# A change to a kernel

A Trainium2 kernel in Tile for eight cores. Each change is traced through the code before it is run; then its result is given, and at the end why.

## The inputs

From the reference program:

~~~python
kernel_name = 'mk_adj_resnorm_d1_adj_r2_6009de'
_drawn_inputs = setup_float32
def setup_float32(seed: int=0):
    np.random.seed(seed)
    _w = jnp.asarray
    def _rec_inputs():
        import jax
        import jax.numpy as jnp
        _gk = jax.random.key(0)
        x = -0.0005207 + 1.001 * jax.random.normal(jax.random.fold_in(_gk, 1), (3327, 128), jnp.float32)
        _a = jax.random.bernoulli(jax.random.fold_in(_gk, 2), 0.00240457, (3327, 3327))
        _a = jnp.logical_or(_a, jnp.eye(3327, dtype=bool))
        _af = _a.astype(jnp.float32)
        _af = _af * jax.random.uniform(jax.random.fold_in(_gk, 3), (3327, 3327), jnp.float32, 0.05, 1)
        adj = _af
        return (x, adj)
    x, adj = _rec_inputs()
    def _L0_gnn_setup():
        import jax, jax.numpy as jnp
        import numpy as np
        D_IN = 128
        D_ATTN = 64
        STEPS = 2
        TOP_P = 0.9
        TAU = 1.0
        LN_EPS = 1e-05
        N_NODES = 4096
        def _top_p_attention(X, W1, W2, W3):
            q = X @ W1.T @ W2.T
            k = X @ W3.T
            logits = q @ k.T / TAU
            probs = jax.nn.softmax(logits, axis=-1)
            idx = jnp.argsort(-probs, axis=-1)
            sp = jnp.take_along_axis(probs, idx, axis=-1)
            cs = jnp.cumsum(sp, axis=-1)
            keep_sorted = cs - sp < TOP_P
            rows = jnp.arange(probs.shape[0])[:, None]
            mask = jnp.zeros(probs.shape, dtype=bool).at[rows, idx].set(keep_sorted)
            A = probs * mask
            return A / jnp.maximum(A.sum(-1, keepdims=True), 1e-12)
        key = jax.random.key(0)
        ks = jax.random.split(key, 8)
        N, d, da, steps = (N_NODES, D_IN, D_ATTN, STEPS)
        X = jax.random.normal(ks[0], (N, d), dtype=jnp.float32)
        S = jax.random.uniform(ks[1], (N, N), dtype=jnp.float32)
        W1 = jax.random.normal(ks[2], (da, d), dtype=jnp.float32) / np.sqrt(d)
        W2 = jax.random.normal(ks[3], (da, da), dtype=jnp.float32) / np.sqrt(da)
        W3 = jax.random.normal(ks[4], (da, d), dtype=jnp.float32) / np.sqrt(d)
        U1 = jax.random.normal(ks[5], (steps, d, d), dtype=jnp.float32) / np.sqrt(d)
        U2 = jax.random.normal(ks[6], (steps, d, d), dtype=jnp.float32) / np.sqrt(d)
        ln_g = jnp.ones((d,), dtype=jnp.float32)
        ln_b = jnp.zeros((d,), dtype=jnp.float32)
        return {'X': X, 'S': S, 'W1': W1, 'W2': W2, 'W3': W3, 'U1': U1, 'U2': U2, 'ln_g': ln_g, 'ln_b': ln_b}
    _L0_gnn_all = _L0_gnn_setup()
    _L0_gnn_in = {k: v for k, v in _L0_gnn_all.items() if k in ('W1', 'W2', 'W3', 'U1', 'U2', 'ln_g', 'ln_b')}
    del _L0_gnn_all
    return {'x': x, 'adj': adj, 'L0_gnn_W1': _L0_gnn_in['W1'], 'L0_gnn_W2': _L0_gnn_in['W2'], 'L0_gnn_W3': _L0_gnn_in['W3'], 'L0_gnn_U1': _L0_gnn_in['U1'], 'L0_gnn_U2': _L0_gnn_in['U2'], 'L0_gnn_ln_g': _L0_gnn_in['ln_g'], 'L0_gnn_ln_b': _L0_gnn_in['ln_b']}
def setup_float32(seed=0):
    import zlib
    import numpy as np
    out = dict(_drawn_inputs(seed))
    spreads = {'L0_gnn_ln_g': (1.0, 0.2), 'L0_gnn_ln_b': (0.0, 0.1)}
    factors = {}
    for name, (base, spread) in spreads.items():
        noise = np.random.default_rng([zlib.crc32(name.encode()), seed]).standard_normal(out[name].shape)
        drawn = base * np.exp(spread * noise) if base else spread * noise
        out[name] = jnp.asarray(drawn.astype(out[name].dtype))
    for name, factor in factors.items():
        out[name] = (out[name] * factor).astype(out[name].dtype)
    return out
def setup_inputs():
    return {k: jnp.asarray(v).astype(jnp.bfloat16) for k, v in setup_float32(0).items()}
~~~

## The kernel

This version passes the check below. Parts that the changes do not touch are left out, as marked.

~~~python
from contextlib import ExitStack
import concourse.bass as bass
import concourse.tile as tile
from concourse import mybir
from concourse.masks import make_identity, make_upper_triangular
F32 = mybir.dt.float32
BF16 = mybir.dt.bfloat16
F16 = mybir.dt.float16
I32 = mybir.dt.int32
ALU = mybir.AluOpType
ACTF = mybir.ActivationFunctionType
AX = mybir.AxisListType
ENG = mybir.EngineType
N = 3327
R = 416
NP = 3328
CW = 208
BITS = 10
HBITS = 9
LOG_LO = -10.43
LOG_SPAN = 10.5
LO_VAL = 2.954e-05
SLACK = 0.0085
AUG = 256.0
# ... lines 25 to 37 left out
ITILES = [(384, 32), (0, 128), (128, 128), (256, 128)]
def input_shard_spec():
    return {}
def kernel(tc, ins, outs):
    nc = tc.nc
    x, adj = ins["x"], ins["adj"]
    W1, W2, W3 = ins["L0_gnn_W1"], ins["L0_gnn_W2"], ins["L0_gnn_W3"]
# ... lines 45 to 47 left out
    with ExitStack() as st:
        cp = st.enter_context(tc.tile_pool(name="const", bufs=1))
        wk = st.enter_context(tc.tile_pool(name="work", bufs=5))
        sm = st.enter_context(tc.tile_pool(name="small", bufs=4))
        psA = st.enter_context(tc.tile_pool(name="psA", bufs=2, space=bass.MemoryType.PSUM))
        psH = st.enter_context(tc.tile_pool(name="psH", bufs=1, space=bass.MemoryType.PSUM))
        psB = st.enter_context(tc.tile_pool(name="psB", bufs=2, space=bass.MemoryType.PSUM))
        def ct(name, shape, dt=BF16):
            return cp.tile(shape, dt, name=name)
        def big():
            return psA.tile([128, 2, 512], F32, name="big")
        def hbig():
            return psH.tile([128, 2, 512], F32, name="hbig")
        def bank():
            return psB.tile([128, 512], F32, name="acc")
        def one(ap):
            return ap.rearrange("p (o r) -> p o r", o=1)
        why = "rank in 0..7 gives 0..2911"
        XT = ct("XT", [128, NP])
        W1s = ct("W1s", [64, 128])
# ... lines 68 to 98 stand in the diff
        nc.gpsimd.memset(xo[:, 1:4, 129:130], 0.0)
        nc.gpsimd.memset(xo[0:32, 0, 129:130], 0.0)
        identH = ct("identH", [128, 128], F16)
        nc.gpsimd.tensor_copy(identH[:], ident[:])
        identF = ct("identF", [128, 128], F32)
# ... lines 104 to 108 left out
        cand = ct("cand", [128, 4, 16, 8], F32)
        nmx = ct("nmx", [128, 4, 4], F32)
        zz = ct("zz", [128, 4, 4], F32)
        nc.gpsimd.memset(cand[:, 0], 0.0)
        nc.gpsimd.memset(nmx[:, 0], 0.0)
        nc.gpsimd.memset(zz[:, 0], 1.0)
        qaug = [ct("qaug0", [128, 4, 67], F16), ct("qaug1", [128, 4, 67], F16)]
        zero1 = ct("zero1", [1, 512])
        nc.gpsimd.memset(zero1[:], 0.0)
        xg1 = ct("xg1", [128, 26, 130])
# ... lines 119 to 173 stand in the diff
            o = b + 384 - 32 * (c % 4)
            nc.sync.dma_start_transpose(out=rTl[:, c:c + 1, :], in_=adj[bass.ds(base, R), o:o + 128])
        U1T = ct("U1T", [128, 256])
        U2T = ct("U2T", [128, 256])
# ... lines 178 to 207 left out
        nc.gpsimd.memset(qaug[0][32:64, 0, :], 0.0)
        for a in (kL[0][:], kL[1][:], kT[1][:].rearrange("p c l -> p (c l)")):
            nc.gpsimd.memset(a[64:128, :], 0.0)
            nc.gpsimd.memset(a[64:67, :], -wstep)
            nc.gpsimd.memset(a[64:66, :], AUG)
# ... lines 213 to 219 stand in the diff
        nc.gpsimd.memset(payM[:, :, :, 129:130], 0.0)
        nc.gpsimd.memset(payL[:, :, 128:129], 1.0)
        nc.gpsimd.memset(payL[:, :, 129:130], 0.0)
        kTl = ct("kTl", [64, R], F16)
        XAT = [ct("XAT0", [128, 512]), ct("XAT1", [128, 512])]
        XFT = [ct("XFT0", [128, 512]), ct("XFT1", [128, 512])]
        for a in XAT + XFT:
            nc.gpsimd.memset(a[:, R:], 0.0)
        for c in range(7):
            b = BASES[c]
            nc.gpsimd.dma_start(xg1[:, 3 * c:3 * c + 3, 0:128], x[b:b + 384, :].rearrange("(s p) d -> p s d", p=128))
        b = BASES[7]
        nc.gpsimd.dma_start(xg1[1:128, 21, 0:128], x[b + 1:b + 128, :])
        nc.gpsimd.dma_start(xg1[:, 22:24, 0:128], x[b + 128:b + 384, :].rearrange("(s p) d -> p s d", p=128))
        nc.gpsimd.dma_start(xg1[0:128, 24, 0:128], x[0:1664, :].rearrange("(c l) d -> c l d", l=R)[:, 384:416, :])
        nc.gpsimd.dma_start(xg1[0:96, 25, 0:128], x[1664:2912, :].rearrange("(c l) d -> c l d", l=R)[:, 384:416, :])
        nc.gpsimd.dma_start(xg1[96:128, 25, 0:128], x[N - 32:N, :])
        junkV = [ct(f"junkV{i}", [128, 128], BF16) for i in range(4)]
        junkA = ct("junkA", [128, 2, R], BF16)
        junkH = ct("junkH", [128, 4 * R], BF16)
        cexp = ct("cexp", [128, 4, 16, 8], F32)
        Eh = ct("Eh", [128, 4, R], F32)
        EhT = ct("EhT", [128, 26, 64], F16)
        amh = ct("amh", [128, 26, 64], F16)
        negm = ct("negm", [128, 4], F32)
        nbt = ct("nbt", [128, 4], F32)
        Tz = ct("Tz", [128, 4], F32)
        nbp = ct("nbp", [128, 4], F32)
        nbk = ct("nbk", [128, 4], F32)
        lof = ct("lof", [128, 4], F32)
        tcl = ct("tcl", [128, 4], F32)
# ... lines 251 to 273 left out
        def logits(dst, rows, lhs, kc, c):
            last = c == 7
            nc.tensor.matmul(dst, lhs, kc, start=True, stop=not last)
            if last:
                nc.tensor.matmul(dst[:, 0:1], ones1[:, 0:rows], neg1[:], start=False, stop=True)
# ... lines 279 to 283 left out
        def dens(accs, floor):
            accM, accL = accs
            d = sm.tile([128, 4], F32, name="d")
            for h, a in enumerate(accs):
                nc.vector.tensor_scalar(d[:, 2 * h:2 * h + 2], a[:, 0:260].rearrange("p (t f) -> p t f", t=2)[:, :, 128], floor, None, op0=ALU.max)
            nc.vector.reciprocal(d[:], d[:])
            return d, [accM[0:32, 0:128], accM[:, 130:258], accL[:, 0:128], accL[:, 130:258]]
        def accumulate(acc, s, lhs, rhs):
            for i, (o, m) in enumerate(ITILES):
                nc.tensor.matmul(acc[i], lhs(o), rhs, start=False, stop=(s == 25 and i % 2 == 1))
        def diffuse(n, xs, own):
            accM, accL, acc = acc_tiles(zrow[n], (bank(), bank()))
# ... lines 296 to 311 stand in the diff
                nc.vector.tensor_tensor(dz[:], negm[:, gs].unsqueeze(2).broadcast_to([128, k, 4]), nmx[:, gs, :], op=ALU.subtract)
                return dz
            def zsum(gs, k, dz):
                nc.vector.tensor_tensor(dz[:], dz[:], zz[:, gs, :], op=ALU.mult)
# ... lines 316 to 423 stand in the diff
                for i, (o, m) in enumerate(ITILES):
                    nc.tensor.matmul(pt[0:67, 0, o:o + m], qaug[n][0:m, i, :], identH[0:m, 0:m], start=True, stop=True)
                nc.scalar.copy(q[64:67, :], pt[64:67, 0, 0:R])
                nc.vector.scalar_tensor_tensor(brk[:, 0, :], lof[:], -SLACK, negm[:], op0=ALU.add, op1=ALU.add)
                nc.vector.tensor_tensor(flagB[:], flag[:], valid[:], op=ALU.mult)
# ... lines 429 to 443 left out
        def main_pass(n, xs, banks):
            state, tiles = {}, {}
            def front(sp):
                pl = big()
                for h in range(2):
                    nc.tensor.matmul(pl[:, h, 0:R], slot_k(n, 2 * sp + h), qT[n][:], start=True, stop=True)
# ... lines 450 to 459 stand in the diff
                if sp == 0:
                    accM, accL, state["acc"] = acc_tiles(zero1, banks())
                    state["banks"] = (accM, accL)
# ... lines 463 to 469 stand in the diff
                nc.vector.tensor_tensor(d[:], d[:], keepf[:], op=ALU.mult)
            for i, (o, m) in enumerate(ITILES):
                if i < 2:
                    nc.vector.tensor_scalar(pay(i), acc[i], d[0:m, i:i + 1], None, op0=ALU.mult)
                else:
                    nc.scalar.activation(pay(i), acc[i], ACTF.Copy, scale=d[0:m, i:i + 1])
        def hard_rows(n, xs, proj, fill, mid, post, ph=None):
            for t in range(4):
                nc.vector.tensor_scalar(Pt[:, t, :], iota1[:].rearrange("p a b -> p (a b)"), rkf[:, t:t + 1], None, op0=ALU.is_equal)
            ph = hbig() if ph is None else ph
# ... lines 480 to 497 left out
            code = sm.tile([128, 2], F32, name="code")
# ... lines 499 to 502 left out
            pi = sm.tile([128, 1], I32, name="pih")
# ... lines 504 to 506 left out
            for k in range(HBITS):
                fd = sm.tile([128, 1], F16, name="fdh")
                nc.vector.scalar_tensor_tensor(junkH[:], ef, pi[:].bitcast(F32), ef, op0=ALU.is_gt, op1=ALU.mult, accum_out=fd[:])
                if k + 1 == HBITS:
                    fill(k)
                nc.tensor.matmul(ph[:, 0, 16 + k:17 + k], J[:], fd[:], start=True, stop=True)
# ... lines 513 to 520 stand in the diff
                        nc.tensor.transpose(pT[0:64, 0, o:o + m], Pt[0:m, t, 0:64], identH[0:m, 0:m])
                    nc.scalar.copy(PT[:, 0:R], pT[0:64, 0, 0:R])
                if k in (5, 6):
# ... lines 524 to 529 left out
                bw = sm.tile([128, 1], F32, name="bwh")
                nc.vector.tensor_scalar(bw[:], ph[:, 0, 16 + k:17 + k], th[:], Wt[:, k:k + 1], op0=ALU.is_ge, op1=ALU.mult)
                mid(k)
                pi = sm.tile([128, 1], I32, name="pih")
# ... lines 534 to 537 left out
            nc.tensor.matmul(ph[:, 1, 64:128], onesH[:], dg[:], start=True, stop=True)
            fill(HBITS)
            nc.vector.tensor_copy(thr[:], ph[:, 1, 64:128])
            pieces = ((0, 7, nc.vector), (7, 14, nc.vector), (14, 20, nc.vector), (20, 26, nc.gpsimd))
# ... lines 542 to 552 stand in the diff
            nc.vector.reciprocal(d[:], d[:])
            nc.tensor.matmul(ph[0:64, 1, 192:320], xht[:], proj, start=True, stop=True)
            nc.vector.tensor_scalar(hrow[:], ph[0:64, 1, 192:320], d[:], None, op0=ALU.mult)
        def scatter_rows(dst):
# ... lines 557 to 565 left out
        def pay(w):
            return lambda i: (payM[:, w, i - 1, 0:128] if i else payL[:, w, 0:128])
        def nothing(k=0):
            pass
# ... lines 570 to 591 stand in the diff
        cnt = count()
        with tc.If(cnt > 0):
            for i, (o, m) in enumerate(ITILES):
                nc.vector.tensor_scalar(pay(0)(i), pay(0)(i), keepf[0:m, i:i + 1], None, op0=ALU.mult)
            with tc.For_i(0, 7, 1):
                hard_rows(0, xs1, ident[:], nothing, nothing, nothing)
# ... lines 598 to 604 stand in the diff
            with tc.collective(replica_groups=groups, shared_outs=[kT[1][0:64], gM[:], gL[:]], sems=3) as cc:
                s0, s1, s2 = cc.sems
                cc.remote_dma_broadcast_einops(kT[1][0:64], kTl[:], remote_sem=s0, repeat="R p f -> S p R f")
                cc.remote_dma_broadcast_einops(gM[:], payM[:].rearrange("p w s f -> p (w s f)"), remote_sem=s1, repeat="R p f -> S p R f")
                cc.remote_dma_broadcast_einops(gL[:], payL[:].rearrange("p w f -> p (w f)"), remote_sem=s2, repeat="R p f -> S p R f")
                cc.wait_inc(s0, 16, acquire=[kT[1][0:64]])
                cc.wait_inc(s1, 16, acquire=[gM[:]])
                cc.wait_inc(s2, 16, acquire=[gL[:]])
        xb = ct("xb", [128, 4, 128], F32)
# ... lines 614 to 621 stand in the diff
        gv = gL[:].rearrange("p (g r) (w f) -> p g r w f", r=4, w=2)
        for r in range(4):
            for g in range(2):
                nc.gpsimd.tensor_copy(xl2[32 * r:32 * r + 32, g, :, :], gv[:, g, r, :, :])
        for w in range(2):
            nc.gpsimd.memset(gM[0:1, 7, 390 * w:390 * w + 130], 0.0)
        def xs2(w):
            def f(s):
                if s < 24:
                    o = 390 * w + 130 * (s % 3)
                    return gM[:, s // 3, o:o + 130]
                return xl2[:, s - 24, w, :]
            return f
        rowsF = ct("rowsF", [128, 4, 128])
        rowsA = ct("rowsA", [128, 4, 128])
        def rF(i):
# ... lines 638 to 650 stand in the diff
            for a, u in terms:
                for j in range(2):
                    s = 2 * h + j
                    lhs = (xp[:, s, :] if s < 3 else xo[:, 0, 0:128]) if a is None else perm(a, s)
                    nc.tensor.matmul(zs[h][:, 128 * j:128 * j + 128], ident[:] if a is None else lhs, lhs if a is None else u, start=False, stop=False)
        Z0 = [(None, None), (XFT[0], U1T[:, 0:128]), (XAT[0], U2T[:, 0:128]), (XFT[1], U1T[:, 128:256])]
        Z1 = [(XAT[1], U2T[:, 128:256])]
        def fill(k):
            if k == -2:
                front(0)
                finishF(facc, rF)
            elif k == -1:
                counts(pr)
                mask(0)
                front(1)
                front(2)
                gather(0)
            elif k < 7:
                masks, fronts, gathers = FILL[k]
                for sp in masks:
                    mask(sp, nc.vector if sp in DVE_MULT else nc.gpsimd)
                for i in range(max(len(fronts), len(gathers))):
                    for sp in gathers[i:i + 1]:
                        gather(sp)
                    for sp in fronts[i:i + 1]:
                        front(sp)
                if k == 6:
                    transposed(rF, XFT[1], nc.scalar.copy)
            elif k == 7:
                state["d"] = sm.tile([128, 4], F32, name="d")
                for h, a in enumerate(mstate["banks"]):
                    nc.vector.tensor_scalar(state["d"][:, 2 * h:2 * h + 2], a[:, 0:260].rearrange("p (t f) -> p t f", t=2)[:, :, 128], 1e-12, None, op0=ALU.max)
            elif k == 8:
                transposed(rA, XAT[1], nc.scalar.copy)
# ... lines 685 to 691 stand in the diff
        def mid(k):
            if k == 7:
                nc.vector.reciprocal(state["d"][:], state["d"][:])
# ... lines 695 to 755 left out
~~~

## The check

Each version is built for the chip and then run in the instruction-level simulator with its race detector on. The run must end, and the outputs must be finite and agree with the reference within bounds. A version can fail by a data race, a semaphore race, a deadlock, NaN or inf, wrong values, a read of memory that it has not written, or a refusal by the build. The simulator fills memory that was never written with NaN and refuses most reads of bytes that still belong to an earlier tile. Tile gives a tile its slot at its first write; tiles of one tag take their slots in the order in which the code first writes them, while other ready work may be reordered; a deadlock over slots is found when the kernel is built.

## Change 1, to the kernel above

~~~diff
--- before.py
+++ after.py
@@ -68,31 +68,38 @@
         W2s = ct("W2s", [64, 64])
         W3s = ct("W3s", [64, 128])
         xo = ct("xo", [128, 4, 130])
+        nc.sync.dma_start(W3s[:], W3[:, :])
+        nc.sync.dma_start(W2s[:], W2[:, :])
+        nc.sync.dma_start(W1s[:], W1[:, :])
         nc.sync.dma_start_transpose(out=one(XT[:, 0:1248]), in_=x[0:1248, :])
         nc.sync.dma_start_transpose(out=one(XT[:, 1248:2912]), in_=x[1248:2912, :])
         nc.sync.dma_start_transpose(out=one(XT[:, 2912:NP]), in_=x[N - R:N, :])
-        nc.scalar.dma_start(W3s[:], W3[:, :])
-        nc.scalar.dma_start(W2s[:], W2[:, :])
-        nc.scalar.dma_start(W1s[:], W1[:, :])
+        nc.scalar.preload_act_table_set("natural_log_exp_and_others")
+        pidp = nc.tensor.partition_id()
         pida = nc.scalar.partition_id()
         basea = nc.s_assert_within(nc.scalar.snap(pida * R - (pida + 1) // 8), 0, N - R, skip_runtime_bounds_check_because=why)
         nc.scalar.dma_start(xo[:, 1:4, 0:128], x[bass.ds(basea, 384), :].rearrange("(s p) d -> p s d", p=128))
         nc.scalar.dma_start(xo[0:32, 0, 0:128], x[bass.ds(basea + 384, 32), :])
         pid = nc.sync.partition_id()
         base = nc.s_assert_within(nc.sync.snap(pid * R - (pid + 1) // 8), 0, N - R, skip_runtime_bounds_check_because=why)
-        nc.scalar.preload_act_table_set("natural_log_exp_and_others")
         psched = ExitStack()
         psched.enter_context(tc.manual_schedule(engines={ENG.Pool}))
         kT = [ct("kT0", [128, 8, R], F16), ct("kT1", [128, 8, R], F16)]
         qT = [ct("qT0", [128, R], F16), ct("qT1", [128, R], F16)]
         kL = [ct("kL0", [128, 256], F16), ct("kL1", [128, 256], F16)]
-        for a in (kT[0][64:128, :, :], qT[0][64:128, :], qT[1][64:128, :]):
-            nc.vector.memset(a, 0.0)
-        nc.vector.memset(kT[0][64:67, :, :], -LOG_SPAN / 2 ** BITS)
-        nc.vector.memset(kT[0][64:66, :, :], AUG)
+        W3T = ct("W3T", [128, 128])
+        nc.vector.memset(W3T[:, 64:128], 0.0)
+        WqT = ct("WqT", [128, 128], F16)
+        nc.vector.memset(WqT[:, 64:128], 0.0)
+        negone = ct("negone", [128, 1], F32)
+        nc.vector.memset(negone[:], -1.0)
         wstep = LOG_SPAN / 2 ** BITS
         ident = ct("ident", [128, 128])
         make_identity(nc, ident[:])
+        kb = ct("kb", [128, 1], F32)
+        nc.gpsimd.memset(kb[:], 0.0)
+        nc.gpsimd.memset(kb[64:67, :], -wstep)
+        nc.gpsimd.memset(kb[64:66, :], AUG)
         nc.gpsimd.memset(xo[32:64, 0, :], 0.0)
         nc.gpsimd.memset(xo[64:128, 0, :], 0.0)
         nc.gpsimd.memset(xo[:, :, 128:129], 1.0)
@@ -119,55 +126,59 @@
         nc.gpsimd.memset(xg1[:, :, 128:129], 1.0)
         nc.gpsimd.memset(xg1[:, :, 129:130], 0.0)
         nc.gpsimd.memset(xg1[0:1, 21, :], 0.0)
-        pw = psB.tile([128, 1024], BF16, name="acc")
-        nc.tensor.transpose(pw[:, 64:128], W3s[:], ident[0:64, 0:64])
-        nc.tensor.transpose(pw[0:64, 0:64], W2s[:], ident[0:64, 0:64])
-        W3T = ct("W3T", [128, 64])
-        nc.vector.tensor_copy(W3T[:], pw[:, 64:128])
-        W2T = ct("W2T", [64, 64])
-        nc.vector.tensor_copy(W2T[:], pw[0:64, 0:64])
-        pw2_ = bank()
-        nc.tensor.matmul(pw2_[:, 0:64], W1s[:], W2T[:], start=True, stop=True)
-        WqT = ct("WqT", [128, 64], F16)
-        nc.vector.tensor_copy(WqT[:], pw2_[:, 0:64])
-        HALF = ((0, 0, 256), (1, 256, R))
-        def split_copy(dst, src):
-            nc.vector.tensor_copy(dst(0, 256), src[:, 0, 0:256])
-            nc.scalar.copy(dst(256, R), src[:, 1, 0:R - 256])
+        def halves(dt=F32):
+            return [psA.tile([128, 2, 512 if dt is F32 else 1024], dt, name="big") for _ in range(2)]
         def project(dst, w, src):
-            pq = big()
-            for h, a, b in HALF:
-                nc.tensor.matmul(pq[0:64, h, 0:b - a], w[:], src[:, a:b], start=True, stop=True)
-            split_copy(lambda a, b: dst[0:64, a:b], pq[0:64])
-        def make_qrow(n, src):
-            pq = bank()
-            for t, (o, m) in enumerate(ITILES):
-                nc.tensor.matmul(pq[0:m, 64 * t:64 * t + 64], src[:, o:o + m], WqT[:], start=True, stop=True)
-            nc.scalar.copy(qaug[n][:, 1:4, 0:64], pq[:, 64:256].rearrange("p (t d) -> p t d", t=3))
-            nc.scalar.copy(qaug[n][0:32, 0, 0:64], pq[0:32, 0:64])
+            pa, pb = halves()
+            m = w.shape[1]
+            nc.tensor.matmul(pa[0:m, 0, 0:256], w, src[:, 0:256], start=True, stop=True)
+            nc.tensor.matmul(pb[0:m, 0, 0:R - 256], w, src[:, 256:R], start=True, stop=True)
+            nc.vector.tensor_copy(dst[0:m, 0:256], pa[0:m, 0, 0:256])
+            nc.scalar.copy(dst[0:m, 256:R], pb[0:m, 0, 0:R - 256])
         def transposed(rows, dst, evac=None):
-            p = psA.tile([128, 2, 1024], BF16, name="big")
+            if evac is None:
+                pa, pb = halves(BF16)
+            else:
+                pa = pb = psA.tile([128, 2, 1024], BF16, name="big")
             for i in (1, 2, 3, 0):
                 o, m = ITILES[i]
-                h, o2 = (0, o) if o < 256 else (1, o - 256)
-                nc.tensor.transpose(p[:, h, o2:o2 + m], rows(i), ident[0:m, 0:m])
+                p, o2 = (pa, o) if pa is pb or o < 256 else (pb, o - 256)
+                nc.tensor.transpose(p[:, 0, o2:o2 + m], rows(i), ident[0:m, 0:m])
             if evac is None:
-                split_copy(lambda a, b: dst[:, a:b], p)
+                nc.vector.tensor_copy(dst[:, 0:256], pa[:, 0, 0:256])
+                nc.scalar.copy(dst[:, 256:R], pb[:, 0, 0:R - 256])
             else:
-                evac(dst[:, 0:256], p[:, 0, 0:256])
-                evac(dst[:, 256:R], p[:, 1, 0:R - 256])
-        for c in range(0, 8, 2):
-            pk = big()
-            for h in range(2):
-                nc.tensor.matmul(pk[0:64, h, 0:R], W3T[:], XT[:, R * (c + h):R * (c + h) + R], start=True, stop=True)
-            nc.vector.tensor_copy(kT[0][0:64, c, :], pk[0:64, 0, 0:R])
-            nc.scalar.copy(kT[0][0:64, c + 1, :], pk[0:64, 1, 0:R])
-        xTo = ct("xTo", [128, R])
-        transposed(lambda i: xo[0:ITILES[i][1], i, 0:128], xTo)
-        project(qT[0], WqT, xTo)
-        make_qrow(0, xTo)
-        rT = ct("rT", [128, 27, R])
-        rTl = ct("rTl", [128, 8, R])
+                evac(dst[:, 0:R], pa[:, 0, 0:R])
+        with tc.manual_schedule(engines={ENG.PE, ENG.DVE, ENG.Activation}):
+            pw = psB.tile([128, 1024], BF16, name="acc")
+            nc.tensor.transpose(pw[:, 64:128], W3s[:], ident[0:64, 0:64])
+            nc.vector.tensor_copy(W3T[:, 0:64], pw[:, 64:128])
+            pks = [big(), big(), hbig()]
+            def kchunk(c):
+                nc.tensor.matmul(pks[c // 2][:, c % 2, 0:R], W3T[:], XT[:, R * c:R * c + R], start=True, stop=True)
+            for c in range(3):
+                kchunk(c)
+            nc.tensor.transpose(pw[0:64, 0:64], W2s[:], ident[0:64, 0:64])
+            W2T = ct("W2T", [64, 64])
+            nc.vector.tensor_copy(W2T[:], pw[0:64, 0:64])
+            nc.vector.tensor_scalar(kT[0][:, 0:2, :], pks[0][:, :, 0:R], kb[:], None, op0=ALU.add)
+            kchunk(3)
+            pw2_ = bank()
+            nc.tensor.matmul(pw2_[:, 0:64], W1s[:], W2T[:], start=True, stop=True)
+            nc.scalar.copy(WqT[:, 0:64], pw2_[:, 0:64])
+            nc.scalar.activation(kT[0][:, 2:4, :], pks[1][:, :, 0:R], ACTF.Identity, bias=kb[:])
+            kchunk(4)
+            kchunk(5)
+            nc.vector.tensor_scalar(kT[0][:, 4:6, :], pks[2][:, :, 0:R], kb[:], None, op0=ALU.add)
+            pks.append(big())
+            kchunk(6)
+            pq = bank()
+            nc.tensor.matmul(pq[:, 0:R], WqT[:], XT[:, bass.ds(pidp * R, R)], start=True, stop=True)
+            nc.vector.tensor_copy(qT[0][:], pq[:, 0:R])
+            kchunk(7)
+            nc.scalar.activation(kT[0][:, 6:8, :], pks[3][:, :, 0:R], ACTF.Identity, bias=kb[:])
+        rT = ct("rT", [128, 25, R])
+        rTl = ct("rTl", [128, 9, R])
         for c in range(8):
             b = BASES[c]
             nc.sync.dma_start_transpose(out=rT[:, 3 * c:3 * c + 3, :], in_=adj[bass.ds(base, R), b:b + 384])
@@ -213,7 +224,8 @@
         ams = [ct(f"am{i}", [128, 2 * R + 96], F16) for i in range(4)]
         for a in ams:
             nc.gpsimd.memset(a[:, 2 * R:], 0.0)
-        nc.gpsimd.memset(rT[:, 26, :], 0.0)
+        nc.gpsimd.memset(rT[:, 24, :], 0.0)
+        nc.gpsimd.memset(rTl[:, 8, :], 0.0)
         payM = ct("payM", [128, 2, 3, 130])
         payL = ct("payL", [32, 2, 130])
         nc.gpsimd.memset(payM[:, :, :, 128:129], 1.0)
@@ -296,16 +308,21 @@
             for i, (o, m) in enumerate(ITILES):
                 nc.tensor.matmul(acc[i], ident[0:m, :], own(i), start=False, stop=False)
             rf = rT[:].rearrange("p s l -> p (s l)")
-            for s in range(26):
+            lf = rTl[:].rearrange("p s l -> p (s l)")
+            for s in range(24):
                 accumulate(acc, s, lambda o: rf[:, R * s + o:R * s + o + 128], xs(s))
+            for c in range(8):
+                r, x_ = 32 * (c % 4), xs(24 + c // 4)
+                for i, (o, m) in enumerate(ITILES):
+                    nc.tensor.matmul(acc[i], lf[r:r + 32, R * c + o:R * c + o + 128], x_[r:r + 32, :], start=False, stop=(c == 7 and i % 2 == 1), tile_position=(r, 0))
             return accM, accL
         def finishF(accs, pay):
             d, acc = dens(accs, 1e-30)
             for i, (o, m) in enumerate(ITILES):
                 nc.scalar.activation(pay(i), acc[i], ACTF.Copy, scale=d[0:m, i:i + 1])
-        def row_phase(n, xs, own, hook):
+        def row_phase(n, xs, own):
             kc, q = kT[n], qT[n]
-            GA, GB = slice(0, 3), slice(3, 4)
+            GA, GC = slice(0, 3), slice(3, 4)
             def mx(gs, k):
                 nc.vector.tensor_reduce(out=negm[:, gs], in_=nmx[:, gs, :], op=ALU.min, axis=AX.X)
                 dz = sm.tile([128, k, 4], F32, name=f"dz{k}")
@@ -316,108 +333,126 @@
                 zt = sm.tile([128, k], F32, name=f"zt{k}")
                 nc.vector.tensor_reduce(out=zt[:], in_=dz[:], op=ALU.add, axis=AX.X)
                 nc.vector.tensor_scalar(Tz[:, gs], zt[:], 0.9, None, op0=ALU.mult)
+                return zt
             pis, fds = {}, {}
-            def setup(gs, k):
-                pis[gs.start] = sm.tile([128, k], F32, name=f"pi{k}")
-                nc.gpsimd.tensor_scalar(pis[gs.start][:], negm[:, gs], -1.0, LOG_LO + LOG_SPAN / 2, op0=ALU.mult, op1=ALU.add)
+            bias = {2: negone}
+            def setup(g0, k):
+                pis[g0] = sm.tile([128, k], F32, name=f"pi{g0}")
+                nc.gpsimd.tensor_scalar(pis[g0][:], negm[:, g0:g0 + k], -1.0, LOG_LO + LOG_SPAN / 2, op0=ALU.mult, op1=ALU.add)
             def aug(gs):
                 nc.gpsimd.tensor_scalar(nbk[:, gs], negm[:, gs], 1.0 / wstep, -LOG_LO / wstep, op0=ALU.mult, op1=ALU.add)
                 nc.gpsimd.tensor_scalar(nbp[:, gs], negm[:, gs], 1.0 / AUG, -LOG_LO / AUG, op0=ALU.mult, op1=ALU.add)
                 nc.gpsimd.tensor_copy(qaug[n][:, gs, 64], nbp[:, gs])
                 nc.gpsimd.tensor_tensor(qaug[n][:, gs, 65], nbp[:, gs], qaug[n][:, gs, 64], op=ALU.subtract)
-            def probe(gs, k):
-                fd = sm.tile([128, k], F32, name=f"fd{k}")
-                fds[gs.start] = fd
+            def probe(g0, k):
+                fd = sm.tile([128, k], F32, name=f"fd{g0}")
+                fds[g0] = fd
                 for j in range(k):
-                    t = gs.start + j
+                    t = g0 + j
                     nc.vector.scalar_tensor_tensor(
-                        junkV[t][:], cand[:, t, :, :].rearrange("p c e -> p (c e)"), pis[gs.start][:, j:j + 1],
+                        junkV[t][:], cand[:, t, :, :].rearrange("p c e -> p (c e)"), pis[g0][:, j:j + 1],
                         cexp[:, t, :, :].rearrange("p c e -> p (c e)"), op0=ALU.is_gt, op1=ALU.mult, accum_out=fd[:, j:j + 1])
-            def step(gs, k, b):
+            def step(g0, k, b):
                 w = LOG_SPAN / 2 ** (b + 1)
                 last = b + 1 == BITS
-                pi = pis[gs.start]
-                pm = sm.tile([128, k], F32, name=f"pm{k}")
-                nc.gpsimd.tensor_scalar(pm[:], pi[:], -(w if last else w / 2), None, op0=ALU.add)
-                bw = sm.tile([128, k], F32, name=f"bw{k}")
-                nc.gpsimd.tensor_scalar(bw[:], fds[gs.start][:], 1.0 if k == 3 else Tz[:, gs], w, op0=ALU.is_ge, op1=ALU.mult)
-                if last:
-                    return nc.gpsimd.tensor_tensor(lof[:, gs], bw[:], pm[:], op=ALU.add)
-                np_ = sm.tile([128, k], F32, name=f"pi{k}")
-                pis[gs.start] = np_
-                return nc.gpsimd.tensor_tensor(np_[:], bw[:], pm[:], op=ALU.add)
+                pi = pis[g0]
+                np_ = sm.tile([128, k], F32, name=f"pi{g0}")
+                if k == 1:
+                    sg = sm.tile([128, 1], F32, name=f"sg{g0}")
+                    nc.scalar.activation(sg[:], fds[g0][:], ACTF.Sign, bias=bias[g0][:])
+                    nc.scalar.activation(np_[:], sg[:], ACTF.Identity, bias=pi[:], scale=w / 2)
+                    if last:
+                        return nc.gpsimd.tensor_scalar(lof[:, g0:g0 + 1], np_[:], -w / 2, None, op0=ALU.add)
+                else:
+                    pm = sm.tile([128, k], F32, name=f"pm{g0}")
+                    nc.gpsimd.tensor_scalar(pm[:], pi[:], -(w if last else w / 2), None, op0=ALU.add)
+                    bw = sm.tile([128, k], F32, name=f"bw{g0}")
+                    nc.gpsimd.tensor_scalar(bw[:], fds[g0][:], 1.0, w, op0=ALU.is_ge, op1=ALU.mult)
+                    if last:
+                        return nc.gpsimd.tensor_tensor(lof[:, g0:g0 + k], bw[:], pm[:], op=ALU.add)
+                    nc.gpsimd.tensor_tensor(np_[:], bw[:], pm[:], op=ALU.add)
+                pis[g0] = np_
             with tc.manual_schedule(engines={ENG.PE, ENG.DVE, ENG.Activation}):
-                pl = big()
-                for g in range(4):
-                    for h in range(2):
-                        logits(pl[32 * g:32 * g + 32, h, 0:R], 32, q[0:64, 384:416], kc[0:64, 2 * g + h, :], 2 * g + h)
                 pk4 = sm.tile([128, 34], F32, name="pk4")
-                for h in range(2):
-                    for e in range(2):
-                        c0 = 8 * (2 * h + e)
-                        nc.vector.max(out=pk4[:, c0:c0 + 8], in_=pl[:, h, CW * e:CW * e + CW])
-                nc.vector.tensor_reduce(out=pk4[:, 32:33], in_=pk4[:, 0:32], op=ALU.max, axis=AX.X, negate=True)
-                nc.scalar.activation(junkA[:], pl[:, :, 0:R], ACTF.Exp, bias=pk4[:, 32:33], scale=1.0, accum_out=pk4[:, 33:34])
-                bi = 0
-                for t in range(1, 4):
+                later = {}
+                def finish(t, g, pl):
+                    if t == 0:
+                        nc.vector.tensor_reduce(out=pk4[:, 32:33], in_=pk4[:, 0:32], op=ALU.max, axis=AX.X, negate=True)
+                        nc.scalar.activation(junkA[:], pl[:, :, 0:R], ACTF.Exp, bias=pk4[:, 32:33], scale=1.0, accum_out=pk4[:, 33:34])
+                        return
+                    nc.vector.tensor_reduce(out=nmx[:, t, g:g + 1], in_=cand[:, t, 4 * g:4 * g + 4, 0], op=ALU.max, axis=AX.X, negate=True)
+                    nc.scalar.activation(junkA[:], pl[:, :, 0:R], ACTF.Exp, bias=nmx[:, t, g:g + 1], scale=1.0,
+                                         accum_out=zz[:, t, g:g + 1])
+                    if t == 1 and g == 3:
+                        p3 = bank()
+                        for j in range(4):
+                            nc.tensor.matmul(p3[0:32, 34 * j:34 * j + 34], identF[:, 32 * j:32 * j + 32], pk4[:], start=True, stop=True)
+                        p3v = p3[0:32, 0:136].rearrange("p (c e) -> p c e", c=4)
+                        nc.scalar.copy(cand[0:32, 0, :, :].rearrange("p (c f) e -> p c (f e)", c=4), p3v[:, :, 0:32])
+                        nc.scalar.copy(nmx[0:32, 0, :], p3v[:, :, 32])
+                        nc.scalar.copy(zz[0:32, 0, :], p3v[:, :, 33])
+                    elif t == 2 and g == 1:
+                        pr_ = bank()
+                        for i, (o, m) in enumerate(ITILES):
+                            nc.tensor.matmul(pr_[0:m, 64 * i:64 * i + 64], q[0:64, o:o + m], identH[0:64, 0:64], start=True, stop=True)
+                        nc.scalar.copy(qaug[n][:, 1:4, 0:64], pr_[:, 64:256].rearrange("p (t d) -> p t d", t=3))
+                        nc.scalar.copy(qaug[n][0:32, 0, 0:64], pr_[0:32, 0:64])
+                    elif t == 3 and g == 0:
+                        later["dz"] = mx(GA, 3)
+                        nc.scalar.activation(later["dz"][:], later["dz"][:], ACTF.Exp)
+                        setup(0, 2)
+                        setup(2, 1)
+                        aug(GA)
+                    elif t == 3 and g == 1:
+                        zsum(GA, 3, later["dz"])
+                        later["ln"] = sm.tile([128, 3], F32, name="lnT")
+                        nc.scalar.activation(later["ln"][:], Tz[:, GA], ACTF.Ln)
+                    elif t == 3 and g == 2:
+                        nc.vector.tensor_tensor(nbt[:, GA], negm[:, GA], later["ln"][:], op=ALU.subtract)
+                        for j in range(3):
+                            nc.scalar.activation(cexp[:, j, :, :], cand[:, j, :, :], ACTF.Exp, bias=nbt[:, j:j + 1], scale=1.0)
+                prev = None
+                items = [(1, 0), (0, 0)] + [(1, g) for g in range(1, 4)] + [(t, g) for t in (2, 3) for g in range(4)]
+                for bi, (t, g) in enumerate(items):
                     o, m = ITILES[t]
-                    for g in range(4):
-                        pl = hbig() if bi % 3 == 1 else big()
-                        bi += 1
+                    pl = hbig() if bi % 3 == 1 else big()
+                    if t == 0:
+                        for g4 in range(4):
+                            for h in range(2):
+                                logits(pl[32 * g4:32 * g4 + 32, h, 0:R], 32, q[:, o:o + m], kc[:, 2 * g4 + h, :], 2 * g4 + h)
+                    else:
                         for h in range(2):
-                            logits(pl[:, h, 0:R], m, q[0:64, o:o + m], kc[0:64, 2 * g + h, :], 2 * g + h)
-                        for h in range(2):
-                            for e in range(2):
-                                nc.vector.max(out=cand[:, t, 4 * g + 2 * h + e, :], in_=pl[:, h, CW * e:CW * e + CW])
-                        nc.vector.tensor_reduce(out=nmx[:, t, g:g + 1], in_=cand[:, t, 4 * g:4 * g + 4, 0], op=ALU.max, axis=AX.X, negate=True)
-                        nc.scalar.activation(junkA[:], pl[:, :, 0:R], ACTF.Exp, bias=nmx[:, t, g:g + 1], scale=1.0,
-                                             accum_out=zz[:, t, g:g + 1])
-                        if t == 1 and g == 1:
-                            p3 = bank()
-                            for j in range(4):
-                                nc.tensor.matmul(p3[0:32, 34 * j:34 * j + 34], identF[:, 32 * j:32 * j + 32], pk4[:], start=True, stop=True)
-                            p3v = p3[0:32, 0:136].rearrange("p (c e) -> p c e", c=4)
-                            nc.scalar.copy(cand[0:32, 0, :, :].rearrange("p (c f) e -> p c (f e)", c=4), p3v[:, :, 0:32])
-                            nc.scalar.copy(nmx[0:32, 0, :], p3v[:, :, 32])
-                            nc.scalar.copy(zz[0:32, 0, :], p3v[:, :, 33])
-                        if t == 3 and g == 0:
-                            dzA = mx(GA, 3)
-                            nc.scalar.activation(dzA[:], dzA[:], ACTF.Exp)
-                            setup(GA, 3)
-                            aug(GA)
-                        elif t == 3 and g == 1:
-                            zsum(GA, 3, dzA)
-                            lnT = sm.tile([128, 3], F32, name="lnT")
-                            nc.scalar.activation(lnT[:], Tz[:, GA], ACTF.Ln)
-                        elif t == 3 and g == 2:
-                            nc.vector.tensor_tensor(nbt[:, GA], negm[:, GA], lnT[:], op=ALU.subtract)
-                            for j in range(3):
-                                nc.scalar.activation(cexp[:, j, :, :], cand[:, j, :, :], ACTF.Exp, bias=nbt[:, j:j + 1], scale=1.0)
-                dzB = mx(GB, 1)
+                            logits(pl[:, h, 0:R], m, q[:, o:o + m], kc[:, 2 * g + h, :], 2 * g + h)
+                    for e in range(4):
+                        dst = pk4[:, 8 * e:8 * e + 8] if t == 0 else cand[:, t, 4 * g + e, :]
+                        nc.vector.max(out=dst, in_=pl[:, e // 2, CW * (e % 2):CW * (e % 2) + CW])
+                        if e == 0 and prev is not None:
+                            finish(*prev)
+                    prev = (t, g, pl)
+                finish(*prev)
+                dzC = mx(GC, 1)
                 nc.scalar.activation(cexp[:, 3, :, :], cand[:, 3, :, :], ACTF.Exp, bias=negm[:, 3:4], scale=1.0)
-                nc.scalar.activation(dzB[:], dzB[:], ACTF.Exp)
-                setup(GB, 1)
-                probe(GA, 3)
-                step(GA, 3, 0)
-                probe(GB, 1)
-                zsum(GB, 1, dzB)
-                step(GB, 1, 0)
-                aug(GB)
-                hook()
-                probe(GA, 3)
-                step(GA, 3, 1)
+                nc.scalar.activation(dzC[:], dzC[:], ACTF.Exp)
+                setup(3, 1)
                 facc = None
-                for b in range(1, BITS):
-                    probe(GB, 1)
-                    if b == 2:
+                for b in range(BITS):
+                    probe(0, 2)
+                    step(0, 2, b)
+                    probe(2, 1)
+                    last_pool = step(2, 1, b)
+                    probe(3, 1)
+                    if b == 0:
+                        zt = zsum(GC, 1, dzC)
+                        bias[3] = sm.tile([128, 1], F32, name="nTz")
+                        nc.vector.tensor_scalar(bias[3][:], Tz[:, GC], -1.0, None, op0=ALU.mult)
+                    last_pool = step(3, 1, b)
+                    if b == 0:
+                        aug(GC)
+                    elif b == 1:
+                        nc.vector.tensor_reduce(out=tcl[:], in_=cand[:, :, :, 7], op=ALU.max, axis=AX.X)
+                    elif b == 2:
                         nc.scalar.activation(zrow[n][:], zero1[:, 0:390], ACTF.Copy, scale=fds[3][0:1, 0:1])
                         facc = diffuse(n, xs, own)
-                    last_pool = step(GB, 1, b)
-                    if b == 1:
-                        nc.vector.tensor_reduce(out=tcl[:], in_=cand[:, :, :, 7], op=ALU.max, axis=AX.X)
-                    if b + 1 < BITS:
-                        probe(GA, 3)
-                        step(GA, 3, b + 1)
                 nc.vector.scalar_tensor_tensor(qaug[n][:, :, 66], lof[:], 1.0 / wstep, nbk[:], op0=ALU.mult, op1=ALU.add)
                 nc.vector.scalar_tensor_tensor(flag[:], lof[:], wstep, tcl[:], op0=ALU.add, op1=ALU.is_lt)
                 pt = big()
@@ -450,10 +485,14 @@
                 ep = wk.tile([128, 2 * R], F16, name="ep")
                 nc.scalar.activation(ep[:].rearrange("p (h l) -> p h l", h=2), pl[:, :, 0:R], ACTF.Exp)
                 tiles[sp] = ep
+            def compare(sp):
+                mk = wk.tile([128, 2 * R], F16, name="mk")
+                nc.vector.tensor_scalar(mk[:], tiles[sp][:], 1.0, None, op0=ALU.is_ge)
+                tiles[sp] = (tiles[sp], mk)
             def mask(sp, eng=nc.vector):
-                ep = tiles[sp]
-                mk = wk.tile([128, 2 * R], F16, name="mk")
-                nc.vector.tensor_scalar(mk[:], ep[:], 1.0, None, op0=ALU.is_ge)
+                if not isinstance(tiles[sp], tuple):
+                    compare(sp)
+                ep, mk = tiles[sp]
                 am = ams[sp % 4]
                 eng.tensor_tensor(am[:, 0:2 * R], ep[:], mk[:], op=ALU.mult)
             def gather(sp):
@@ -463,7 +502,7 @@
                 am = ams[sp % 4]
                 for h in range(2):
                     accumulate(state["acc"], 2 * sp + h, lambda o: am[:, R * h + o:R * h + o + 128], xs(2 * sp + h))
-            return state, front, mask, gather
+            return state, front, compare, mask, gather
         def finishA(accs, pay, keep):
             d, acc = dens(accs, 1e-12)
             if keep:
@@ -513,8 +552,7 @@
                 pm = sm.tile([128, 1], F32, name="pmh")
                 last = k + 1 == HBITS
                 nc.vector.tensor_tensor(pm[:], pi[:], Wt[:, (k if last else k + 1):(k + 1 if last else k + 2)], op=ALU.subtract)
-                if k + 1 < HBITS:
-                    fill(k)
+                fill(k if k + 1 < HBITS else k + 0.5)
                 if k == 4:
                     pT = psA.tile([128, 2, 1024], F16, name="big")
                     for t, (o, m) in enumerate(ITILES):
@@ -542,11 +580,15 @@
             for s0, s1, eng in pieces[3:] + pieces[:3]:
                 nc.vector.tensor_tensor(amh[:, s0:s1, :], EhT[:, s0:s1, :], thr[:].unsqueeze(1).broadcast_to([128, s1 - s0, 64]), op=ALU.is_ge)
                 eng.tensor_tensor(amh[:, s0:s1, :], amh[:, s0:s1, :], EhT[:, s0:s1, :], op=ALU.mult)
-            order = [s for p in (0, 1, 3, 2) for s in range(pieces[p][0], pieces[p][1])]
-            for s in order:
-                nc.tensor.matmul(ph[:, 1, 128:192], xs(s)[:, 0:128], amh[:, s, :], start=(s == order[0]), stop=(s == order[-1]))
-            for s in order:
-                nc.tensor.matmul(ph[0:64, 0, 32:33], amh[:, s, :], xs(s)[:, 128:129], start=(s == order[0]), stop=(s == order[-1]))
+            first, final = pieces[0][0], pieces[2][1] - 1
+            def weighted(p):
+                for s in range(pieces[p][0], pieces[p][1]):
+                    nc.tensor.matmul(ph[:, 1, 128:192], xs(s)[:, 0:128], amh[:, s, :], start=(s == first), stop=(s == final))
+            def sums(p):
+                for s in range(pieces[p][0], pieces[p][1]):
+                    nc.tensor.matmul(ph[0:64, 0, 32:33], amh[:, s, :], xs(s)[:, 128:129], start=(s == first), stop=(s == final))
+            for f, p in ((weighted, 0), (weighted, 3), (sums, 0), (weighted, 1), (sums, 3), (sums, 1), (weighted, 2), (sums, 2)):
+                f(p)
             nc.vector.tensor_copy(xht[:], ph[:, 1, 128:192])
             d = sm.tile([64, 1], F32, name="dh")
             nc.vector.tensor_scalar(d[:], ph[0:64, 0, 32:33], 1e-12, None, op0=ALU.max)
@@ -570,22 +612,22 @@
         def xs1(s):
             return xg1[:, s, :]
         nc.gpsimd.tensor_copy(kL[0][0:64, :].rearrange("p (c l) -> p c l", c=8), kT[0][0:64, :, 384:416])
-        def leftovers():
-            for c in range(8):
-                r = 32 * (c % 4)
-                nc.scalar.copy(rT[r:r + 32, 24 + c // 4, :], rTl[r:r + 32, c, :])
-        facc, last_pool = row_phase(0, xs1, lambda i: xo[0:ITILES[i][1], i, :], leftovers)
+        facc, last_pool = row_phase(0, xs1, lambda i: xo[0:ITILES[i][1], i, :])
         with tc.manual_schedule(engines={ENG.DVE}):
-            hb = hbig()
-            mstate, front, mask, gather = main_pass(0, xs1, lambda: (hb[:, 0, :], hb[:, 1, :]))
+            mstate, front, compare, mask, gather = main_pass(0, xs1, lambda: (bank(), bank()))
+            front(0)
+            front(1)
+            compare(0)
+            finishF(facc, pay(1))
             for sp in range(13):
-                front(sp)
-                mask(sp)
+                if sp < 11:
+                    front(sp + 2)
+                if sp < 12:
+                    compare(sp + 1)
+                mask(sp, nc.gpsimd if sp in (1, 4, 7, 9) else nc.vector)
                 gather(sp)
-                if sp == 0:
-                    finishF(facc, pay(1))
-                elif sp == 2:
-                    pr = bank()
+                if sp == 2:
+                    pr = hbig()[:, 0, :]
                     ranks(pr)
                     counts(pr)
             finishA(mstate["banks"], pay(0), False)
@@ -598,7 +640,7 @@
                 scatter_rows(pay(0))
                 nc.vector.tensor_scalar(rkf[:], rkf[:], -64.0, None, op0=ALU.add)
         transposed(pay(0), XAT[0])
-        project(kTl, W3T, XAT[0])
+        project(kTl, W3T[:, 0:64], XAT[0])
         gM = ct("gM", [128, 8, 780])
         gL = ct("gL", [32, 8, 260])
         with tc.issue_after(last_pool.ins):
@@ -614,8 +656,7 @@
         nc.gpsimd.tensor_tensor(xb[:, 0:3, :], xp[:], gb[:, 1:2, :].broadcast_to([128, 3, 128]), op=ALU.add)
         nc.gpsimd.tensor_tensor(xb[:, 3, :], xo[:, 0, 0:128], gb[:, 1, :], op=ALU.add)
         psched.close()
-        project(qT[1], WqT, XAT[0])
-        make_qrow(1, XAT[0])
+        project(qT[1], WqT[:], XAT[0])
         transposed(pay(1), XFT[0])
         nc.gpsimd.tensor_copy(kL[1][0:64, :].rearrange("p (c l) -> p c l", c=8), kT[1][0:64, :, 384:416])
         xl2 = ct("xl2", [128, 2, 2, 130])
@@ -638,13 +679,13 @@
             return rowsF[0:ITILES[i][1], i, :]
         def rA(i):
             return rowsA[0:ITILES[i][1], i, :]
-        facc, _ = row_phase(1, xs2(1), lambda i: payM[:, 1, i - 1, :] if i else payL[:, 1, :], nothing)
+        facc, _ = row_phase(1, xs2(1), lambda i: payM[:, 1, i - 1, :] if i else payL[:, 1, :])
         sched = ExitStack()
         sched.enter_context(tc.manual_schedule(engines={ENG.DVE, ENG.PE, ENG.Activation}))
         ph = hbig()
         pr = ph[:, 0, 480:512]
         ranks(pr)
-        mstate, front, mask, gather = main_pass(1, xs2(0), lambda: (bank(), bank()))
+        mstate, front, _, mask, gather = main_pass(1, xs2(0), lambda: (bank(), bank()))
         zs = [None, None]
         state = {}
         def zterms(h, terms):
@@ -685,7 +726,10 @@
                 for h in range(2):
                     zs[h] = bank()
                     nc.tensor.matmul(zs[h][:, 0:256], zero1[:, 0:128], zero1[:, 0:256], start=True, stop=False)
-                    zterms(h, Z0)
+                    if h == 0:
+                        zterms(h, Z0)
+            elif k == HBITS - 0.5:
+                zterms(1, Z0)
             elif k == HBITS:
                 zterms(0, Z1)
                 zterms(1, Z1)
~~~

### Trace

1. Hunks in order.
   - Weight loads move to the sync queue. `pidp` is added on PE. The memsets of rows 64:128 of kT[0], qT[0] and qT[1] go. W3T and WqT become [128,128] with zeroed right halves. `negone` and `kb` are new.
   - The prologue is rebuilt with manual order on PE, DVE and ACT, using tags big, hbig and acc. `project` and `transposed` without evac use two bigs.
   - Pad memsets move to rT slot 24 and rTl slot 8.
   - `diffuse` reads rTl directly with K=32 matmuls.
   - `row_phase` has new order, Sign steps and groups (0,2), (2,1), (3,1).
   - `compare` is split from `mask`. `fill(k + 0.5)` is new. The weighted and sums matmuls interleave.
   - The n=0 main pass takes its accumulators from acc and `pr` from hbig. `zterms(1, Z0)` moves to 8.5.

2. Who writes rows 64:128 now that the memsets are gone? `W3T[:, 64:128]` is zero, so each kchunk's rows 64:128 are zero, and adding `kb[:]` leaves AUG in rows 64 and 65, -wstep in row 66 and 0 elsewhere. That matches the removed constants. For qT[0], WqT columns 64:128 are zero and all 128 rows are copied. For qT[1], `project(qT[1], WqT[:], XAT[0])` gives m = 128, so the whole tile is written. kT[1] rows 64:128 keep their Pool memsets. The full-K logits therefore add 0·256, which is 0. Closed by these writers.

3. Does `XT[:, bass.ds(pidp * R, R)]` select the right rows? Rank 0 takes 0:416. Rank 3 takes 1248:1664, x rows 1248 on. Rank 7 takes 2912:3328, filled from `x[N - R:N]`, which is x[2911:3327]; `base` for rank 7 is 2912 - 1 = 2911. The largest end, 3328, equals NP. No range assertion surrounds this one; the others subtract `(pid + 1) // 8` and need a tighter limit than 2912. The moving operand here is an SBUF slice over all 128 partitions, as `WqT[:]` is. F16 weights against a BF16 moving operand also occurred in the old `project`.

4. Prologue slots. big: pks[0] and pks[1] fill both, and pks[3] reuses pks[0], whose reader on DVE precedes kchunk(6). hbig: pks[2], read by DVE. acc: pw, pw2_, then pq on pw's slot, whose two DVE copies come earlier. PE order: kchunk(3), the W1 matmul (needs W2T, copied earlier on DVE), kchunk(4). Each wait points backward in the written order, so no cycle forms. One DVE or ACT read spans two banks of a pks tile, as the old `junkA` activation did.

5. `transposed` without evac: i=1 and i=2 write pa 0:256; i=3 writes pb 0:128; i=0 writes pb 128:160. The copies read 256 and R - 256 = 160 columns. With evac, all 416 BF16 columns sit in one bank of 1024. Both are exact.

6. `row_phase` items: bi=0 is (1,0) on big, bi=1 is (0,0) on hbig, bi=2 (1,1) and bi=3 (1,2) on big, bi=4 (1,3) on hbig, up to bi=12, (3,3). bi=3 needs bi=0's slot, finished within bi=1. bi=4 needs bi=1's hbig, finished within bi=2. bi=9 needs bi=6, finished within bi=7. In acc, p3 is taken in bi=5 and pr_ after (2,1); both are read by ACT before `diffuse` takes two banks.

7. Is pk4 complete before p3? Its last columns are written in finish(0,0), during bi=2; p3 comes in bi=5. mx(GA) runs in finish(3,0), after every t=0, 1, 2 value. cexp for t=0..2 is written in finish(3,2), before probe(0,2). Sound.

8. Sign step: the old result was pi - w/2 plus w or 0, that is pi ± w/2. The new one is pi + sign·w/2. For the last bit the old gave pi or pi - w; the new gives pi ± w/2 - w/2, the same. Group 2's bias is -1, and group 3's is -Tz, set at b=0 before step(3,1,0). Exact equality would give sign 0, a single point that costs half a step. The last step(3,1,9) returns an instruction, so `last_pool.ins` exists.

9. Padding in `diffuse`: tile 0 has o=384 and reads 128 columns. For s=23 it reads 96 columns into slot 24, zeroed. For c=7 it reaches rTl slot 8, zeroed. For c=3 it reads rTl slot 4, written by its transpose; those columns only reach output rows that `dens` does not return. Values: rows r:r+32 of chunk c against xs(24 + c//4)[r:r+32] are the pairs the removed copies made.

10. The K=32 matmuls use row tiles 0, 32, 64 and 96, all into the same two banks. The Trainium skill's PSUM page says different row tiles may not access one bank at the same time and that software must see to it. Is any pair simultaneous? Order: c=0 writes M, M, L, L from row tile 0; c=1 writes M, M, L, L from row tile 32. c=0's last M and c=1's first M have two serial L matmuls of row tile 0 between them. c=0's i=3 (L) may run beside c=1's i=0 (M), which is another bank. c=1's i=2 (L) follows two serial 130-column matmuls of its own row tile, about 260 columns after c=0's i=3 began, against 130 columns plus roughly 128 of drain. The TensorE page states that matmuls start and complete in program order. So same-bank neighbours are spaced, but narrowly, and only queue order stands behind it. The step ends with a residual risk and no shown overlap.

11. n=0 main pass: the facc banks are held until `finishF(facc, pay(1))`, written before gather(0) calls `banks()`. front(2) needs front(0)'s big, freed by its exp. ep has three live of 5, mk two. `pr = hbig()[:, 0, :]` finds hbig free after bi=10. The Pool masks are F16 SBUF tensor_tensors, legal there.

12. Hard rows: weighted lives in bank 1 and sums in bank 0, so their start flags do not clear one another. first is 0 and final is 19, and pieces 0 and 2 open and close both groups; s=20..25 fall between. fill(8.5) matches `HBITS - 0.5`, and zs[1] is opened at k=8 before it. For n=0 the callback accepts any k.

13. Weighing: rows, slots, indices and search arithmetic all close. The riskiest new access is the row-tiled accumulation into accM and accL; it is held by the M, M, L, L order and in-order matmuls. A detector that demands more than queue order across row tiles would report a bank conflict, which is the main alternative. The forecast is a pass, with little confidence.

Verdict before the run: it passes the check (chance of passing: 57 in 100).

### Result

The version failed with a data race.

~~~text
concourse.bass_interp.WorkerRaceCondition: Worker process crashed during simulation: 1 (exit code 1), 2 (exit code 1), 3 (exit code 1), 4 (exit code 1), 5 (exit code 1), 6 (exit code 1), 7 (exit code 1), 8 (exit code 1)
Worker 1 raised bass_rust.PsumBankConflict: PSUM bank conflict (core 0): PE WRITE(acc_605) and the earlier PE WRITE(acc_605) both use PSUM bank 7, partitions 0-31, and nothing orders them: the earlier instruction is PE instruction #316 and engine PE is only synchronized with PE instructions through #108. PSUM collision: two Tensor Engine matmuls from different row tiles (stationary operands at SBUF partitions 0 and 32, tiling mode 32x128) write the same PSUM bank quadrant (partitions 0-127 and 0-127) without ordering. The PE array runs different row tiles of one tiling mode concurrently; on tr [cut]
Prior Instruction I-710 :  PE Matmult out=[dt.float32@acc_605_set+130:[[512, 128], [1, 130]]] in=[dt.bfloat16@xg1_178_set+3120:[[3380, 32], [1, 130]], dt.bfloat16@rTl_214_set:[[3744, 32], [1, 128]]] start_tensor_calc=False stop_tensor_calc=False tile_size=(32, 128) tile_position=(0, 0) ldweights=False  layer=timed_kernel
Current Instruction I-713 :  PE Matmult out=[dt.float32@acc_605_set:[[512, 128], [1, 130]]] in=[dt.bfloat16@xg1_178_set+111280:[[3380, 32], [1, 130]], dt.bfloat16@rTl_214_set+120608:[[3744, 32], [1, 128]]] start_tensor_calc=False stop_tensor_calc=False tile_size=(32, 128) tile_position=(32, 0) ldweights=False  layer=timed_kernel
Prior Instruction Traceback:
File "kernel.py", line 615, in kernel
facc, last_pool = row_phase(0, xs1, lambda i: xo[0:ITILES[i][1], i, :])
File "kernel.py", line 455, in row_phase
facc = diffuse(n, xs, own)
File "kernel.py", line 317, in diffuse
nc.tensor.matmul(acc[i], lf[r:r + 32, R * c + o:R * c + o + 128], x_[
~~~

## Trying a fix

The message names two PE writes of acc_605, bank 7, from row tiles 0 and 32, with PE synchronized only through #108. I-710 writes offset 130 from rTl slot 0: c=0, i=1. I-713 reads rTl at 120608 = 32*3744 + 2*R - 32*... of the next row tile and writes offset 0: c=1, i=0. The added `tile_position=(r, 0)` matmuls in `diffuse` start that sequence; step 10 trusted queue order, which does not order row tiles. The message's end is cut. A repair must supply one row tile for all chunks, without the removed ACT copies. All 128 rows of every rTl chunk are written, so full-K matmuls work if the other rows of x are zero. Both `row_phase` calls need it.

~~~diff
--- before.py
+++ after.py
@@ -227,4 +227,6 @@
         nc.gpsimd.memset(rT[:, 24, :], 0.0)
         nc.gpsimd.memset(rTl[:, 8, :], 0.0)
+        xm = ct("xm", [128, 8, 130])
+        nc.gpsimd.memset(xm[:], 0.0)
         payM = ct("payM", [128, 2, 3, 130])
         payL = ct("payL", [32, 2, 130])
@@ -313,7 +315,6 @@
                 accumulate(acc, s, lambda o: rf[:, R * s + o:R * s + o + 128], xs(s))
             for c in range(8):
-                r, x_ = 32 * (c % 4), xs(24 + c // 4)
                 for i, (o, m) in enumerate(ITILES):
-                    nc.tensor.matmul(acc[i], lf[r:r + 32, R * c + o:R * c + o + 128], x_[r:r + 32, :], start=False, stop=(c == 7 and i % 2 == 1), tile_position=(r, 0))
+                    nc.tensor.matmul(acc[i], lf[:, R * c + o:R * c + o + 128], xm[:, c, :], start=False, stop=(c == 7 and i % 2 == 1))
             return accM, accL
         def finishF(accs, pay):
@@ -613,4 +614,9 @@
             return xg1[:, s, :]
         nc.gpsimd.tensor_copy(kL[0][0:64, :].rearrange("p (c l) -> p c l", c=8), kT[0][0:64, :, 384:416])
+        def spread(xs):
+            for c in range(8):
+                r = 32 * (c % 4)
+                nc.gpsimd.tensor_copy(xm[r:r + 32, c, :], xs(24 + c // 4)[r:r + 32, :])
+        spread(xs1)
         facc, last_pool = row_phase(0, xs1, lambda i: xo[0:ITILES[i][1], i, :])
         with tc.manual_schedule(engines={ENG.DVE}):
@@ -680,4 +686,5 @@
         def rA(i):
             return rowsA[0:ITILES[i][1], i, :]
+        spread(xs2(1))
         facc, _ = row_phase(1, xs2(1), lambda i: payM[:, 1, i - 1, :] if i else payL[:, 1, :])
         sched = ExitStack()
~~~

Every leftover matmul now contracts 128 rows, so no row-tile pair remains in `diffuse`. Rows outside a chunk's 32 meet zeros in `xm` and finite adjacency values, so the sums are unchanged. `xm` takes 2080 bytes per partition, against 1664 freed by xTo and one fewer R-wide slot. The second spread waits for the first diffusion's reads. The chief risk is a later fault in the rebuilt search or main pass, which this stop hid. Chance of passing: 72 in 100.

The patched version passed the check.

The run confirms the cause and the cure: `diffuse` keeps its direct reads of `rTl`, now over 128 rows, and its leftover matmuls no longer come from different row tiles. One row tile for all chunks is one repair, not the only one, as the text before the run has it: separate banks for the row tiles, or a wait between them, would also meet the rule. The offset that the text before the run leaves unfinished is 120608 = 32*3744 + R + 384, which is row 32, c=1, o=384. It does not test the patch on a chip. Given up are the 32-row contraction and part of the saving in copied data: the change had removed eight ACT copies of 416 columns, made in the first phase only, and `spread` makes eight Pool copies of 130 columns in each of the two phases. One `xm` serves both phases, so the second `spread` waits for the first diffusion's reads.

## Why change 1 failed

The rule comes from the Trainium skill's PSUM page: different row tiles may not access one bank at the same time, and software must synchronize them. Before the change, `leftovers` copied the 32-row pieces into slots 24 and 25 of `rT`, and `accumulate` contracted 128 rows for each of the 26 slots, so these sums met no change of row tile.

The page measures error 1004 or wrong sums when such writes meet on a chip. Whether this pair, with two matmuls between them, would overlap on a chip is not run.

The trace in hindsight. Step 10 went wrong after finding the very place and quoting the right rule. It named a residual risk but argued from spacing: for the M pair, "two serial L matmuls of row tile 0 between them"; for the L pair after it, "about 260 columns" against "130 columns plus roughly 128 of drain". The latter is a margin of 2 columns in an estimate, and both were offered as if they were ordering.

It took matmuls that start and complete in program order for synchronization across row tiles. The Trainium skill's TensorE page states that order, but it also has different row tiles running concurrently, about 4 ns apart. The loop has no synchronization between row tiles: every `c` shares one `acc`, and all its writers are on PE.

Step 13 then called the accumulation "held by the M, M, L, L order and in-order matmuls", which is false, listed the conflict only as an alternative and forecast a pass. The patched version keeps the slots, item order and search arithmetic of steps 2 to 9 and passed the check.

To carry over, when a change makes matmuls from different row tiles of one tiling mode write the same quadrant of one PSUM bank, whether or not they accumulate, treat queue order and estimated spacing as no ordering: check that the writes go to different banks or are explicitly synchronized.
